# A change to a kernel

A Trainium2 kernel in Tile. Each change is traced through the code before it is run; then its result is given, and at the end why.

## The inputs

From the reference program:

~~~python
kernel_name = 'mk_cond_seq_d2_seqx_r2_03b7c5'
~~~

The reference program's inputs, by name, type and shape:

~~~text
x: float32 [32, 128, 512]
cond_1024: float32 [32, 512]
mask_BxS_bf0: bool [32, 128]
L0_cond_W_ada: float32 [512, 512]
L0_cond_b_ada: float32 [512]
L0_cond_ln1_g: float32 [512]
L0_cond_ln1_b: float32 [512]
L0_cond_Wqkv: float32 [3072, 512]
L0_cond_qn_g: float32 [64]
L0_cond_qn_b: float32 [64]
L0_cond_kn_g: float32 [64]
L0_cond_kn_b: float32 [64]
L0_cond_Wout: float32 [512, 1024]
L0_cond_mlp_g: float32 [512]
L0_cond_mlp_b: float32 [512]
L0_cond_Wgate: float32 [8, 512]
L0_cond_fc1s: float32 [8, 2048, 512]
L0_cond_b1s: float32 [8, 2048]
L0_cond_fc2s: float32 [8, 512, 2048]
L0_cond_b2s: float32 [8, 512]
L1_cond_w_adaln1: float32 [1024, 512]
L1_cond_b_adaln1: float32 [1024]
L1_cond_w_adaln2: float32 [1024, 512]
L1_cond_b_adaln2: float32 [1024]
L1_cond_wq: float32 [512, 512]
L1_cond_bq: float32 [512]
L1_cond_wk: float32 [512, 512]
L1_cond_bk: float32 [512]
L1_cond_wv: float32 [512, 512]
L1_cond_bv: float32 [512]
L1_cond_wo: float32 [512, 512]
L1_cond_bo: float32 [512]
L1_cond_w1: float32 [2048, 512]
L1_cond_b1: float32 [2048]
L1_cond_w2: float32 [512, 2048]
L1_cond_b2: float32 [512]
~~~

## The kernel

This version passes the check below. Parts that the changes do not touch are left out, as marked.

~~~python
import math
from contextlib import ExitStack
import concourse.bass as bass
import concourse.tile as tile
from concourse import mybir
from concourse.masks import make_identity
from concourse._compat import with_exitstack
F32 = mybir.dt.float32
BF16 = mybir.dt.bfloat16
I32 = mybir.dt.int32
U8 = mybir.dt.uint8
AF = mybir.ActivationFunctionType
ALU = mybir.AluOpType
AX = mybir.AxisListType
PSUM = bass.MemoryType.PSUM
DRAM = bass.MemoryType.DRAM
P = 128
S = 128
D = 512
DC = D // P
H0, HD0 = 16, 64
H1, HD1 = 16, 32
E, DD = 8, 2048
MLP = 2048
EPS = 1e-5
# ... lines 26 to 35 left out
PE, DVE, ACT, POOL, SP = "PE", "DVE", "ACT", "POOL", "SP"
ENGINES = (PE, DVE, ACT, POOL, SP)
class Buf:
    __slots__ = ("cls", "shape", "dtype", "name", "tile", "left", "end", "writers", "readers")
    def __init__(self, cls, shape, dtype, name, tile=None):
        self.cls, self.shape, self.dtype, self.name, self.tile = cls, shape, dtype, name, tile
        self.left, self.end = 0, 0.0
        self.writers, self.readers = {}, {}
    @property
    def t(self):
        if self.tile is None:
            self.tile = self.cls.pool.tile(self.shape, self.dtype, tag=self.cls.name, name=self.name)
        return self.tile
class Slots:
    def __init__(self, pool, name, n):
        self.pool, self.name = pool, name
        self.free = [0.0] * n
class Op:
    __slots__ = ("alts", "prio", "job", "keep", "deps", "n", "ready", "next", "bufs", "lat", "done", "table", "seq")
class Sched:
    WAIT = {PE: 0.30, DVE: 0.16, ACT: 0.16, POOL: 0.25, SP: 0.1}
    def __init__(self, window):
        self.ops, self.window = [], window
    def op(self, eng, us, fn, w=(), r=(), prio=0.0, job=0, keep=0, lat=0.0, table=None, also=()):
        o = Op()
        o.alts = {eng: (us, fn)}
        for e, u, f in also:
            o.alts[e] = (u, f)
        o.prio, o.job, o.keep, o.lat, o.table = prio, job, keep, lat, table
        o.deps, o.next, o.ready, o.done, o.seq = set(), [], 0.0, False, len(self.ops)
        o.bufs = []
        for accesses, writes in ((r, False), (w, True)):
            for a in accesses:
                b, part = a if isinstance(a, tuple) else (a, None)
                if b not in o.bufs:
                    o.bufs.append(b)
                if part is None:
                    hit = [x for s in b.writers.values() for x in s]
                    if writes:
                        hit += [x for s in b.readers.values() for x in s]
                else:
                    hit = b.writers.get(part, []) + b.writers.get(None, [])
                    if writes:
                        hit = hit + b.readers.get(part, []) + b.readers.get(None, [])
                o.deps.update(hit)
                if writes:
                    if part is None:
                        b.writers, b.readers = {None: [o]}, {}
                    else:
                        b.writers[part] = [o]
                        b.readers[part] = []
                else:
                    b.readers.setdefault(part, []).append(o)
        o.deps.discard(o)
        for b in o.bufs:
            b.left += 1
        o.n = len(o.deps)
        for d in o.deps:
            d.next.append(o)
        self.ops.append(o)
        return o
    def run(self):
# ... lines 98 to 107 left out
        table = None
        live = set()
# ... lines 110 to 133 left out
        while left:
            best = None
            for e in ENGINES:
# ... lines 137 to 139 left out
                for o in cand[e]:
# ... lines 141 to 144 left out
                    us = o.alts[e][0]
# ... lines 146 to 151 left out
                if pick is not None:
                    _, o, at, us = pick
# ... lines 154 to 159 left out
            _, e, o, at, us = best
            for a in o.alts:
                cand[a].remove(o)
            for b in o.bufs:
                if b.cls is not None and b.tile is None:
                    b.cls.free.sort()
                    k = max(i for i, f in enumerate(b.cls.free) if f <= at)
                    b.cls.free.pop(k)
                    b.t
            o.alts[e][1]()
            o.done = True
            left -= 1
            end = at + us
            plan.append((e, at, us, o.prio))
            free[e] = end
            if e == ACT and o.table is not None:
                table = o.table
            for b in o.bufs:
                b.left -= 1
                b.end = max(b.end, end + o.lat)
                if b.left == 0 and b.cls is not None:
                    b.cls.free.append(b.end + 0.2)
            for x in o.next:
                x.n -= 1
                wait = 0.0 if (len(x.alts) == 1 and e in x.alts and not o.lat) else self.WAIT[e]
                x.ready = max(x.ready, end + o.lat + wait)
                if x.n == 0 and x.job in live:
                    offer(x)
            jobs[o.job] -= 1
            while front < len(order) and jobs[order[front]] == 0:
                front += 1
# ... lines 191 to 206 stand in the diff
        for g in list(active):
            if next(g, "end") == "end":
                active.remove(g)
@with_exitstack
def tile_kernel(ctx: ExitStack, tc: tile.TileContext, x, condT, mask, cols, w_ada, wqkv, wout, wgate,
                fc1, fc2, b2s, w_adaln1, w_adaln2, wq, wk, wv, wo, w1, w2, bo, b2, out):
    nc = tc.nc
    NB = x.shape[0]
    NT = NB * S
    KCAP = NT // E
    NH = KCAP // P
    GW = D + E
    const = ctx.enter_context(tc.tile_pool(name="const", bufs=1))
    dram = ctx.enter_context(tc.tile_pool(name="dram", bufs=1, space=DRAM))
    wpool = ctx.enter_context(tc.tile_pool(name="wpool", bufs=12))
    tok = dram.tile([NT, GW], F32, name="tok")
    acc = dram.tile([NT, D], F32, name="acc")
    def load_w(src, k0, n0, name):
        t = wpool.tile([P, 4, 512], F32, tag="w", name=name)
        nc.sync.dma_start(
            t, src[k0 : k0 + 512, n0 : n0 + 512].rearrange("(k p) n -> p k n", p=P)
        )
        return t
    ident = const.tile([P, P], F32, name="ident")
    make_identity(nc, ident)
    ones = const.tile([P, P], BF16, name="ones")
# ... lines 233 to 248 left out
    def col(name, i=0):
        return prm[:, COL[name] + i : COL[name] + i + 1]
    cT = const.tile([P, DC, NB], F32, name="cT")
    nc.sync.dma_start(cT, condT.rearrange("(k p) b -> p k b", p=P))
    wada_t = load_w(w_ada, 0, 0, "wada")
    wg = const.tile([P, DC, E], F32, name="wg")
    nc.sync.dma_start(wg, wgate.rearrange("(k p) e -> p k e", p=P))
    hshift = const.tile([P, DC, NB], F32, name="hshift")
    ss1 = const.tile([P, 8, NB], F32, name="ss1")
    ss2 = const.tile([P, 8, NB], F32, name="ss2")
    g_all = const.tile([P, NB, E], F32, name="g_all")
    idx = const.tile([P, E, NH], I32, name="idx")
    def rsqrt(pool, v, tag):
        shape = list(v.shape)
        y = pool.tile(shape, F32, tag=tag + "y", name=tag + "y")
        t = pool.tile(shape, F32, tag=tag + "t", name=tag + "t")
        nc.vector.tensor_scalar(y.bitcast(I32), v.bitcast(I32), -0.5, float(0x5F3759DF), ALU.mult, ALU.add)
        for _ in range(4):
            nc.vector.scalar_tensor_tensor(t, y, -0.5, y, ALU.mult, ALU.mult)
            nc.vector.tensor_tensor(t, t, v, ALU.mult)
            nc.vector.scalar_tensor_tensor(y, t, 1.5, y, ALU.add, ALU.mult)
        return y
    def layernorm(pool, src, dst):
        st = pool.tile([P, 6], F32, tag="ln_st", name="ln_st")
        nc.vector.bn_stats(st, src)
        mv = pool.tile([P, 2], F32, tag="ln_mv", name="ln_mv")
        nc.vector.bn_aggr(mv, st)
        v = pool.tile([P, 1], F32, tag="ln_v", name="ln_v")
        nc.vector.tensor_scalar(v, mv[:, 1:2], EPS, None, ALU.add)
        r = rsqrt(pool, v, "ln_")
        nc.vector.tensor_scalar(dst, src, mv[:, 0:1], r, ALU.subtract, ALU.mult)
    def transpose4(dst, src):
        for c in range(4):
            nc.tensor.transpose(dst[:, c * P : (c + 1) * P], src[:, c * P : (c + 1) * P], ident)
# ... lines 283 to 432 stand in the diff
    def load_expert(e):
        f1, f2 = [], []
        for j in range(4):
            f1.append(load_w(fc1[e], 0, j * 512, f"fc1_{e}_{j}"))
            f2.append(load_w(fc2[e], j * 512, 0, f"fc2_{e}_{j}"))
        ew[e] = (f1, f2)
    load_expert(0)
    with ExitStack() as rt:
        rp = rt.enter_context(tc.tile_pool(name="route", bufs=1))
        r2 = rt.enter_context(tc.tile_pool(name="route2", bufs=2))
        ps_r = rt.enter_context(tc.tile_pool(name="routeps", bufs=2, space=PSUM))
        ps_a = rt.enter_context(tc.tile_pool(name="adaps", bufs=2, space=PSUM))
        def adaln():
            for n, (ss, nm) in enumerate(((ss1, "b_adaln1"), (ss2, "b_adaln2"))):
                for c in range(8):
                    pa = ps_a.tile([P, 512], F32, tag="pa", name=f"pad_{n}_{c}")
                    for k in range(DC):
                        nc.tensor.matmul(pa[:, :NB], wad_t[2 * n + c // 4][:, k, (c % 4) * P : (c % 4 + 1) * P],
                                         cT[:, k, :], start=(k == 0), stop=(k == DC - 1))
                    nc.vector.tensor_scalar(ss[:, c, :], pa[:, :NB], col(nm, c), 1.0 if c < 4 else 0.0,
                                            ALU.add, ALU.add)
        adaln()
        def per_expert(a):
            return a.unsqueeze(1).to_broadcast([P, NB, E])
        def count(m, name):
            c = r2.tile([P, E], BF16, tag="cnt", name=name)
            with nc.allow_low_precision(reason="whole numbers up to 32"):
                nc.vector.tensor_reduce(c, m.rearrange("p b e -> p e b"), AX.X, ALU.add)
            pc = ps_r.tile([P, 512], F32, tag="pr", name=name + "p")
# ... lines 462 to 465 left out
        for bit in range(29, -1, -1):
            cand = r2.tile([P, E], I32, tag="cand", name=f"cand_{bit}")
            nc.vector.tensor_scalar(cand, thr, 1 << bit, None, ALU.bitwise_or)
            ge = r2.tile([P, NB, E], BF16, tag="cmp", name=f"cmp_{bit}")
            nc.vector.tensor_tensor(ge, g_all, per_expert(cand.bitcast(F32)), ALU.is_ge)
            pc = count(ge, f"cn_{bit}")
            keep = r2.tile([P, E], I32, tag="keep", name=f"keep_{bit}")
# ... lines 473 to 475 left out
        def prefix(m, name):
# ... lines 477 to 485 left out
            pp = ps_r.tile([P, 512], F32, tag="pr", name=name + "p")
            pv = pp[:, : NB * E]
# ... lines 488 to 496 left out
        first = rp.tile([P, NB, E], BF16, name="first")
# ... lines 498 to 521 left out
        for e in range(E):
            oh = r2.tile([P, NB, P], BF16, tag="oh", name=f"oh_{e}")
# ... lines 524 to 527 left out
            pi = ps_r.tile([P, 512], F32, tag="pr", name=f"pi_{e}")
# ... lines 529 to 531 left out
            pv = pi[:, : NH * 2].rearrange("p (h two) -> p h two", two=2)
            row = r2.tile([P, NH], F32, tag="row", name=f"row_{e}")
# ... lines 534 to 536 left out
    with ExitStack() as mo:
        ep = mo.enter_context(tc.tile_pool(name="moe", bufs=2))
        gp = mo.enter_context(tc.tile_pool(name="moeg", bufs=2 * NH))
        sml = mo.enter_context(tc.tile_pool(name="moesml", bufs=4))
        ps_acc = mo.enter_context(tc.tile_pool(name="moeacc", bufs=1, space=PSUM))
        ps_h = mo.enter_context(tc.tile_pool(name="moeh", bufs=2, space=PSUM))
        ps_tr = mo.enter_context(tc.tile_pool(name="moetr", bufs=2, space=PSUM))
# ... lines 544 to 553 left out
        def normed(e):
            gT = ep.tile([P, DC, KCAP], F32, tag="gT", name=f"gT_{e}")
            gTs[e] = gT
            for h in range(NH):
                xn = ep.tile([P, D], F32, tag="xn", name=f"xn_{e}_{h}")
                layernorm(sml, xgs[e][h][:, :D], xn)
                tp = ps_tr.tile([P, 512], F32, tag="tr", name=f"tpg_{e}_{h}")
                transpose4(tp, xn)
                for c in range(DC):
                    nc.vector.tensor_scalar(gT[:, c, h * P : (h + 1) * P], tp[:, c * P : (c + 1) * P],
                                            col("mlp_g", c), col("mlp_b", c), ALU.mult, ALU.add)
                yield
        def expert(e):
# ... lines 567 to 582 left out
            for c in range(NC):
# ... lines 584 to 588 left out
                                     start=(c == 0), stop=(c == NC - 1))
                yield
            for h in range(NH):
                y = ep.tile([P, D], F32, tag="y", name=f"y_{e}_{h}", bufs=4)
                nc.vector.tensor_tensor(y, ya[h], b2t, ALU.add)
                nc.vector.tensor_scalar(y, y, xgs[e][h][:, D + e : D + e + 1], None, ALU.mult)
                nc.gpsimd.indirect_dma_start(
                    out=acc[:, :], out_offset=bass.IndirectOffsetOnAxis(ap=idx[:, e, h : h + 1], axis=0),
                    in_=y, in_offset=None, compute_op=ALU.add,
                )
        gather(0)
        run_all(normed(0))
        for e in range(E):
            if e + 1 < E:
                load_expert(e + 1)
                gather(e + 1)
            else:
                l1w["q"], l1w["k"], l1w["v"], l1w["o"] = (
                    load_w(w, 0, 0, f"w{n}") for n, w in (("q", wq), ("k", wk), ("v", wv), ("o", wo))
                )
                l1w["1"] = [load_w(w1, 0, j * 512, f"w1_{j}") for j in range(4)]
                l1w["2"] = [load_w(w2, j * 512, 0, f"w2_{j}") for j in range(4)]
            run_all(expert(e), normed(e + 1) if e + 1 < E else None)
    GB = 2
    NG = NB // GB
# ... lines 614 to 639 stand in the diff
        nc.sync.dma_start(b2_t, b2.partition_broadcast(P))
        mk = cp.tile([P, NT // 4], I32, name="mk")
        nc.sync.dma_start(mk, mask.partition_broadcast(P))
        mk8 = mk.bitcast(U8)
        z = cp.tile([P, NB], F32, name="z")
        nc.vector.tensor_reduce(z, mk8.rearrange("p (b s) -> p b s", s=S), AX.X, ALU.add)
        nc.vector.tensor_scalar(z, z, -1.0, float(S), ALU.mult, ALU.add)
        nc.vector.tensor_scalar(z, z, 1.0, None, ALU.min)
        zr = cp.tile([P, NB], F32, name="zr")
        nc.vector.reciprocal(zr, z)
        nc.vector.tensor_tensor(z, z, zr, ALU.mult)
        bvb = cp.tile([P, DC, P], F32, name="bvb")
        for c in range(DC):
            nc.vector.tensor_copy(bvb[:, c, :], col("bv", c).to_broadcast([P, P]))
        pb0 = psp.tile([P, D], F32, tag="ps", name="pb0")
        for c in range(DC):
# ... lines 656 to 687 stand in the diff
                    xn.t, s.t, mv.t[:, 2 * i : 2 * i + 1], y.t[:, i : i + 1], ALU.subtract, ALU.mult),
                    w=[xn], r=[s, mv, y], prio=pr, job=job)
                sch.op(PE, 4 * TR, lambda tp=tp, xn=xn: transpose4(tp.t, xn.t), w=[tp], r=[xn], prio=pr, job=job)
                for c in range(DC):
                    def ev(e, tp=tp, c=c, i=i):
                        o_, x_ = dst[c // 2].t[:, c % 2, (off + i) * S : (off + i + 1) * S], tp.t[:, c * P : (c + 1) * P]
                        b = b0 + off + i
                        sc_, sh_ = ss[:, c, b : b + 1], ss[:, 4 + c, b : b + 1]
                        if e == DVE:
                            nc.vector.tensor_scalar(o_, x_, sc_, sh_, ALU.mult, ALU.add)
                        else:
                            nc.scalar.activation(o_, x_, AF.Identity, bias=sh_, scale=sc_)
                    sch.op(DVE, dve_us(P, 2), lambda ev=ev: ev(DVE), also=[(ACT, act_us(P, 2), lambda ev=ev: ev(ACT))],
                           w=[(dst[c // 2], (c % 2, off + i))], r=[tp], prio=pr, job=job)
        def group(g):
            b0 = g * GB
            pr = g * 1000.0
            x2 = [row(f"x2_{g}_{i}") for i in range(GB)]
            for i in range(GB):
                sch.op(SP, 0.06, lambda i=i: nc.sync.dma_start(x2[i].t, acc[(b0 + i) * S : (b0 + i + 1) * S, :]),
                       w=[x2[i]], lat=3.0, prio=pr, job=g)
            nT = [row(f"nT_{g}_{j}", (P, 2, GT)) for j in range(2)]
            norm_T(x2, nT, ss1, b0, f"a1_{g}", pr - 820, g)
            qT = [row(f"qT_{g}_{j}", (P, 2, GT)) for j in range(2)]
            kT = [row(f"kT_{g}_{j}", (P, 2, GT)) for j in range(2)]
            for dst, w_, bn in ((qT, "q", "bq"), (kT, "k", "bk")):
                for c in range(DC):
                    pq = bank(f"p{w_}_{g}_{c}", (P, GT))
# ... lines 716 to 720 left out
                    sch.op(DVE, dve_us(GT, 1), lambda pq=pq, dst=dst, bn=bn, c=c: nc.vector.tensor_scalar(
                        dst[c // 2].t[:, c % 2, :], pq.t, col(bn, c), None, ALU.add),
                        also=[(ACT, act_us(GT, 1), lambda pq=pq, dst=dst, bn=bn, c=c: nc.scalar.activation(
# ... lines 724 to 726 left out
            for i in range(GB):
                pv = bank(f"pv_{g}_{i}")
# ... lines 729 to 733 left out
                sch.op(ACT, act_us(D), lambda pv=pv, i=i: nc.scalar.copy(v[i].t, pv.t),
                       also=[(DVE, dve_us(D), lambda pv=pv, i=i: nc.vector.tensor_copy(v[i].t, pv.t))],
                       w=[v[i]], r=[pv], prio=pr - 820 + 10, job=g)
            sm_scale = 1.0 / math.sqrt(HD1)
            x3 = [row(f"x3_{g}_{i}") for i in range(GB)]
            for i in range(GB):
                b = b0 + i
                pa = pr + 100 + 30 * i
# ... lines 742 to 747 left out
                po = bank(f"po_{g}_{i}")
                rsum = sml(f"rsum_{g}_{i}", H1)
                scs = [bank(f"sc_{g}_{i}_{r}", (P, 4, S)) for r in range(4)]
                for t in range(4):
                    def quad(t=t, scs=scs, bs=bs):
                        for r in range(4):
                            rs = slice(r * 32, r * 32 + 32)
# ... lines 755 to 757 left out
                for r in range(4):
                    sm, nm, pe = row(f"sm_{g}_{i}_{r}", (P, 4, S)), sml(f"nm_{g}_{i}_{r}", 4), row(f"pe_{g}_{i}_{r}", (P, 4, S))
# ... lines 760 to 766 left out
                    for t in range(4):
                        h = 4 * t + r
                        sch.op(ACT, 0.5, lambda sm=sm, nm=nm, pe=pe, t=t, h=h, rsum=rsum: nc.scalar.activation(
                            pe.t[:, t, :], sm.t[:, t, :], AF.Exp, bias=nm.t[:, t : t + 1], scale=sm_scale,
                            accum_out=rsum.t[:, h : h + 1]),
# ... lines 772 to 779 left out
                    def pv4(pT=pT, po=po, i=i, r=r):
                        for t in range(4):
                            h = 4 * t + r
                            nc.tensor.matmul(po.t[:, h * HD1 : (h + 1) * HD1], pT.t[:, t, :],
                                             v[i].t[:, h * HD1 : (h + 1) * HD1], start=True, stop=True)
# ... lines 785 to 895 left out
~~~

## The check

Each version is built for the chip and then run in the instruction-level simulator with its race detector on. The run must end, and the outputs must be finite and agree with the reference within bounds. A version can fail by a data race, a semaphore race, a deadlock, NaN or inf, wrong values, a read of memory that it has not written, or a refusal by the build. The simulator fills memory that was never written with NaN and refuses most reads of bytes that still belong to an earlier tile. Tile gives a tile its slot at its first write; tiles of one tag take their slots in the order in which the code first writes them, while other ready work may be reordered; a deadlock over slots is found when the kernel is built.

## Change 1, to the kernel above

~~~diff
--- before.py
+++ after.py
@@ -191,16 +191,62 @@
             if front < len(order):
                 admit()
         return plan
-def interleave(gens, lag):
-    waiting, active, since = list(gens), [], lag
-    while waiting or active:
-        if waiting and (not active or since >= lag):
-            active.append(waiting.pop(0))
-            since = 0
-        for g in list(active):
-            if next(g, "end") == "end":
-                active.remove(g)
-        since += 1
+def mm_us(n, count=1):
+    return count * 2 * max(2 * n / 2400 + 0.0025, 0.11)
+TR = 0.11
+def dve_us(n, ptrs=0, half=False):
+    return 0.15 + n / (1920 if half else 960) + 0.06 * ptrs
+def act_us(n, ptrs=0):
+    return 0.19 + n / 1200 + 0.093 * ptrs
+def pool_us(n):
+    return 0.2 + n / 550
+class Stage:
+    def __init__(self, nc, ctx, tc, name, window, rows=44, smls=24):
+        self.nc, self.sch = nc, Sched(window=window)
+        rowp = ctx.enter_context(tc.tile_pool(name=name + "rows", bufs=rows))
+        smlp = ctx.enter_context(tc.tile_pool(name=name + "sml", bufs=smls))
+        self.psp = ctx.enter_context(tc.tile_pool(name=name + "ps", bufs=8, space=PSUM))
+        self.rows, self.smls, self.banks = Slots(rowp, "row", rows), Slots(smlp, "sml", smls), Slots(self.psp, "ps", 8)
+    def row(self, name, shape=(P, D)):
+        return Buf(self.rows, list(shape), F32, name)
+    def sml(self, name, n):
+        return Buf(self.smls, [P, n], F32, name)
+    def bank(self, name, shape=(P, D)):
+        return Buf(self.banks, list(shape), F32, name)
+    def stands(self, t):
+        return Buf(None, None, None, None, tile=t)
+    def newton(self, v, n, name, pr, job):
+        nc, sch = self.nc, self.sch
+        y, t = self.sml(name + "y", n), self.sml(name + "t", n)
+        us = dve_us(n)
+        sch.op(DVE, us, lambda: nc.vector.tensor_scalar(
+            y.t.bitcast(I32), v.t.bitcast(I32), -0.5, float(0x5F3759DF), ALU.mult, ALU.add),
+            w=[y], r=[v], prio=pr, job=job)
+        for _ in range(3):
+            sch.op(DVE, us, lambda: nc.vector.scalar_tensor_tensor(t.t, y.t, -0.5, y.t, ALU.mult, ALU.mult),
+                   w=[t], r=[y], prio=pr, job=job)
+            sch.op(DVE, us, lambda: nc.vector.tensor_tensor(t.t, t.t, v.t, ALU.mult),
+                   w=[t], r=[t, v], prio=pr, job=job)
+            sch.op(DVE, us, lambda: nc.vector.scalar_tensor_tensor(y.t, t.t, 1.5, y.t, ALU.add, ALU.mult),
+                   w=[y], r=[t, y], prio=pr, job=job)
+        return y
+    def normed(self, srcs, name, pr, job):
+        nc, sch, n = self.nc, self.sch, len(srcs)
+        mv, v = self.sml(name + "mv", 2 * n), self.sml(name + "v", n)
+        for i, s in enumerate(srcs):
+            st = self.sml(f"{name}st{i}", 6)
+            sch.op(DVE, dve_us(D), lambda st=st, s=s: nc.vector.bn_stats(st.t, s.t), w=[st], r=[s], prio=pr, job=job)
+            sch.op(DVE, 0.17, lambda st=st, i=i: nc.vector.bn_aggr(mv.t[:, 2 * i : 2 * i + 2], st.t),
+                   w=[(mv, i)], r=[st], prio=pr, job=job)
+        sch.op(DVE, 0.15, lambda: nc.vector.tensor_scalar(
+            v.t, mv.t.rearrange("p (n two) -> p n two", two=2)[:, :, 1], EPS, None, ALU.add),
+            w=[v], r=[mv], prio=pr, job=job)
+        return mv, self.newton(v, n, name, pr, job)
+    def copy(self, out, src, n, dst, pr, job, part=None, first=ACT):
+        nc = self.nc
+        ways = {ACT: (ACT, act_us(n), lambda: nc.scalar.copy(out(), src())),
+                DVE: (DVE, dve_us(n), lambda: nc.vector.tensor_copy(out(), src()))}
+        return ways[first], [ways[ACT if first == DVE else DVE]]
 def run_all(*gens):
     active = [g for g in gens if g is not None]
     while active:
@@ -283,150 +329,213 @@
     def bcast(a, n):
         return a.unsqueeze(2).to_broadcast([a.shape[0], a.shape[1], n])
     with ExitStack() as l0:
-        xpool = l0.enter_context(tc.tile_pool(name="xpool", bufs=4))
-        xts = {}
+        st = Stage(nc, l0, tc, "l0", window=3, rows=46, smls=40)
+        sch, row, sml, bank, stands = st.sch, st.row, st.sml, st.bank, st.stands
+        sm_scale = 1.0 / math.sqrt(HD0)
+        wqkv_t, wout_t = {}, {}
+        wq_b = {}
+        x_b = {}
         def load_x(b):
-            if b < NB:
-                xts[b] = xpool.tile([P, D], F32, tag="x", name=f"x_{b}")
-                nc.sync.dma_start(xts[b], x[b])
+            x_b[b] = row(f"x_{b}")
+            sch.op(SP, 0.06, lambda b=b: nc.sync.dma_start(x_b[b].t, x[b]), w=[x_b[b]], lat=3.0, prio=b * 100 - 190,
+                   job=b // 2)
         load_x(0)
         load_x(1)
-        wqkv_t = [load_w(wqkv, 0, j * 512, f"wqkv_{j}") for j in range(6)]
-        wout_t = [load_w(wout, k * 512, 0, f"wout_{k}") for k in range(2)]
-        big = l0.enter_context(tc.tile_pool(name="l0big", bufs=2))
-        mid = l0.enter_context(tc.tile_pool(name="l0mid", bufs=3))
-        sml = l0.enter_context(tc.tile_pool(name="l0sml", bufs=4))
-        ps_mm = l0.enter_context(tc.tile_pool(name="l0mm", bufs=2, space=PSUM))
-        ps_sc = l0.enter_context(tc.tile_pool(name="l0sc", bufs=2, space=PSUM))
-        ps_tr = l0.enter_context(tc.tile_pool(name="l0tr", bufs=2, space=PSUM))
-        ps_o = l0.enter_context(tc.tile_pool(name="l0o", bufs=2, space=PSUM))
-        sT = sml.tile([P, DC, NB], F32, tag="sT", name="sT", bufs=1)
-        nc.scalar.activation(sT, cT, AF.Silu)
+        hs_b = stands(hshift)
+        for i, j in enumerate((4, 5, 0, 1, 2, 3)):
+            wqkv_t[j] = wpool.tile([P, 4, 512], F32, tag="w", name=f"wqkv_{j}")
+            wq_b[j] = stands(wqkv_t[j])
+            sch.op(SP, 0.06, lambda j=j: nc.sync.dma_start(
+                wqkv_t[j], wqkv[0:512, j * 512 : (j + 1) * 512].rearrange("(k p) n -> p k n", p=P)),
+                w=[wq_b[j]], lat=6.0 + 5.0 * i, prio=-180, job=0)
+        wo_b = []
+        for k in range(2):
+            wout_t[k] = wpool.tile([P, 4, 512], F32, tag="w", name=f"wout_{k}")
+            wo_b.append(stands(wout_t[k]))
+            sch.op(SP, 0.06, lambda k=k: nc.sync.dma_start(
+                wout_t[k], wout[k * 512 : (k + 1) * 512, :].rearrange("(k p) n -> p k n", p=P)),
+                w=[wo_b[k]], lat=40.0, prio=-170, job=0)
+        for j in range(4):
+            wm = sml(f"wm_{j}", 32)
+            wv_ = wqkv_t[j].rearrange("p k (h d) -> p (k h) d", d=HD0)
+            sch.op(DVE, 2.3, lambda wm=wm, wv_=wv_: nc.vector.tensor_reduce(wm.t, wv_, AX.X, ALU.add),
+                   w=[wm], r=[wq_b[j]], prio=-100, job=0)
+            sch.op(DVE, 0.2, lambda wm=wm: nc.vector.tensor_scalar(wm.t, wm.t, 1.0 / HD0, None, ALU.mult),
+                   w=[wm], r=[wm], prio=-100, job=0)
+            sch.op(DVE, 2.3, lambda wm=wm, wv_=wv_: nc.vector.tensor_tensor(wv_, wv_, bcast(wm.t, HD0), ALU.subtract),
+                   w=[wq_b[j]], r=[wq_b[j], wm], prio=-100, job=0)
+        sT = row("sT", (P, DC, NB))
+        sch.op(ACT, 0.5, lambda: nc.scalar.activation(sT.t, cT, AF.Silu), w=[sT], prio=-120, job=0, table="silu")
+        ada_b = stands(wada_t)
+        sch.op(SP, 0.01, lambda: None, w=[ada_b], lat=9.0, prio=-300, job=0)
         for c in range(DC):
-            pa = ps_tr.tile([P, 512], F32, tag="tr", name=f"pa_{c}")
-            for k in range(DC):
-                nc.tensor.matmul(pa[:, :NB], wada_t[:, k, c * P : (c + 1) * P], sT[:, k, :],
-                                 start=(k == 0), stop=(k == DC - 1))
-            nc.vector.tensor_scalar(hshift[:, c, :], pa[:, :NB], col("b_ada", c), col("ln1_b", c), ALU.add, ALU.add)
-        def l0_batch(b):
-            load_x(b + 2)
-            xt = xts[b]
-            xn = mid.tile([P, D], F32, tag="xn", name=f"xn_{b}", bufs=2)
-            layernorm(sml, xt, xn)
-            tp = ps_tr.tile([P, 512], F32, tag="tr", name=f"tpx_{b}")
-            transpose4(tp, xn)
-            hT = mid.tile([P, DC, S], F32, tag="hT", name=f"hT_{b}", bufs=2)
+            pa = bank(f"pa_{c}")
+            def ada(pa=pa, c=c):
+                for k in range(DC):
+                    nc.tensor.matmul(pa.t[:, :NB], wada_t[:, k, c * P : (c + 1) * P], sT.t[:, k, :],
+                                     start=(k == 0), stop=(k == DC - 1))
+            sch.op(PE, mm_us(NB, DC), ada, w=[pa], r=[sT, ada_b], prio=-110, job=0)
+            sch.op(DVE, 0.25, lambda pa=pa, c=c: nc.vector.tensor_scalar(
+                hshift[:, c, :], pa.t[:, :NB], col("b_ada", c), col("ln1_b", c), ALU.add, ALU.add),
+                w=[(hs_b, c)], r=[pa], prio=-110, job=0)
+        def pair(g):
+            job, b0 = g, 2 * g
+            prn = b0 * 100 - 130
+            if g:
+                load_x(b0)
+                load_x(b0 + 1)
+            xs = [x_b[b0], x_b[b0 + 1]]
+            mv, y = st.normed(xs, f"n1_{g}", prn, job)
+            lg = sml(f"lg_{g}", 2 * E)
+            for i in range(2):
+                batch(b0 + i, i, job, mv, y, lg)
+            pg = b0 * 100 + 150
+            gm, gs = sml(f"gm_{g}", 2), sml(f"gs_{g}", 2)
+            lv = lambda a: a.rearrange("p (n e) -> p n e", e=E)
+            sch.op(DVE, 0.17, lambda: nc.vector.tensor_reduce(gm.t, lv(lg.t), AX.X, ALU.max), w=[gm], r=[lg], prio=pg, job=job)
+            sch.op(DVE, 0.17, lambda: nc.vector.tensor_tensor(lv(lg.t), lv(lg.t), bcast(gm.t, E), ALU.subtract),
+                   w=[lg], r=[lg, gm], prio=pg, job=job)
+            sch.op(ACT, 0.25, lambda: nc.scalar.activation(lg.t, lg.t, AF.Exp), w=[lg], r=[lg], prio=pg, job=job, table="exp")
+            sch.op(DVE, 0.17, lambda: nc.vector.tensor_reduce(gs.t, lv(lg.t), AX.X, ALU.add), w=[gs], r=[lg], prio=pg, job=job)
+            sch.op(DVE, 0.17, lambda: nc.vector.reciprocal(gs.t, gs.t), w=[gs], r=[gs], prio=pg, job=job)
+            gb = stands(None)
+            sch.op(DVE, 0.17, lambda: nc.vector.tensor_tensor(
+                g_all[:, b0 : b0 + 2, :], lv(lg.t), bcast(gs.t, E), ALU.mult), w=[gb], r=[lg, gs], prio=pg, job=job)
+            sch.op(SP, 0.06, lambda: nc.sync.dma_start(
+                tok[b0 * S : (b0 + 2) * S, D:].rearrange("(b p) e -> p b e", p=P), g_all[:, b0 : b0 + 2, :]),
+                r=[gb], lat=3.0, prio=pg, job=job)
+        def batch(b, i, job, mv, y, lg):
+            pb = b * 100.0
+            prn = pb - 130
+            xt = x_b[b]
+            xn, tx, hT = row(f"xn_{b}"), bank(f"tpx_{b}"), row(f"hT_{b}", (P, DC, S))
+            sch.op(DVE, dve_us(D, 2, True), lambda: nc.vector.tensor_scalar(
+                xn.t, xt.t, mv.t[:, 2 * i : 2 * i + 1], y.t[:, i : i + 1], ALU.subtract, ALU.mult),
+                w=[xn], r=[xt, mv, y], prio=prn, job=job)
+            sch.op(PE, 4 * TR, lambda: transpose4(tx.t, xn.t), w=[tx], r=[xn], prio=prn, job=job)
             for c in range(DC):
-                nc.vector.tensor_scalar(hT[:, c, :], tp[:, c * P : (c + 1) * P], col("ln1_g", c),
-                                        hshift[:, c, b : b + 1], ALU.mult, ALU.add)
-            yield
-            qk = big.tile([P, 2 * H0, HD0], F32, tag="qk", name=f"qk_{b}")
-            v = big.tile([P, H0 * HD0], F32, tag="v", name=f"v_{b}")
-            mean = sml.tile([P, 2 * H0], F32, tag="mean", name=f"mean_{b}")
-            var = sml.tile([P, 2 * H0], F32, tag="var", name=f"var_{b}")
-            for j in range(6):
-                pq = ps_mm.tile([P, 512], F32, tag="mm", name=f"pq_{b}_{j}")
+                def ev(e, c=c):
+                    o_, x_ = hT.t[:, c, :], tx.t[:, c * P : (c + 1) * P]
+                    if e == DVE:
+                        nc.vector.tensor_scalar(o_, x_, col("ln1_g", c), hshift[:, c, b : b + 1], ALU.mult, ALU.add)
+                    else:
+                        nc.scalar.activation(o_, x_, AF.Identity, bias=hshift[:, c, b : b + 1], scale=col("ln1_g", c))
+                sch.op(DVE, dve_us(P, 2), lambda ev=ev: ev(DVE), also=[(ACT, act_us(P, 2), lambda ev=ev: ev(ACT))],
+                       w=[(hT, c)], r=[tx, hs_b], prio=prn, job=job)
+            pp = pb - 50
+            v = [row(f"v_{b}_{j}") for j in range(2)]
+            qk = [row(f"qk_{b}_{j}", (P, 8, HD0)) for j in range(4)]
+            var = sml(f"var_{b}", 2 * H0)
+            for n, j in enumerate((4, 5, 0, 2, 1, 3)):
+                pq = bank(f"pq_{b}_{j}")
                 for k in range(DC):
-                    nc.tensor.matmul(pq, hT[:, k, :], wqkv_t[j][:, k, :], start=(k == 0), stop=(k == DC - 1))
-                if j < 4:
-                    hs = slice(j * 8, (j + 1) * 8)
-                    pv = pq.rearrange("p (h d) -> p h d", d=HD0)
-                    nc.vector.tensor_reduce(mean[:, hs], pv, AX.X, ALU.add)
-                    nc.vector.tensor_scalar(mean[:, hs], mean[:, hs], 1.0 / HD0, None, ALU.mult)
-                    nc.vector.tensor_tensor(qk[:, hs, :], pv, bcast(mean[:, hs], HD0), ALU.subtract)
-                    sq = mid.tile([P, 8, HD0], F32, tag="sq", name=f"sq_{b}_{j}", bufs=2)
-                    nc.scalar.activation(sq, qk[:, hs, :], AF.Square)
-                    nc.vector.tensor_reduce(var[:, hs], sq, AX.X, ALU.add)
-                else:
-                    nc.scalar.copy(v[:, (j - 4) * 512 : (j - 3) * 512], pq)
-                yield
-            nc.vector.tensor_scalar(var, var, 1.0 / HD0, EPS, ALU.mult, ALU.add)
-            rstd = rsqrt(sml, var, "qk_")
-            for j in range(4):
-                hs = slice(j * 8, (j + 1) * 8)
-                nc.gpsimd.tensor_tensor(qk[:, hs, :], qk[:, hs, :], bcast(rstd[:, hs], HD0), ALU.mult)
-            yield
-            qkT = big.tile([P, 2, H0 // 2, S], F32, tag="qkT", name=f"qkT_{b}")
-            qkf = qk.rearrange("p h d -> p (h d)")
-            for j in range(4):
-                tp = ps_tr.tile([P, 512], F32, tag="tr", name=f"tpq_{b}_{j}")
-                transpose4(tp, qkf[:, j * 512 : (j + 1) * 512])
-                dst = qkT[:, j // 2, (j % 2) * 4 : (j % 2) * 4 + 4, :].rearrange("p h s -> p (h s)")
-                if j < 2:
-                    nc.scalar.activation(dst, tp, AF.Identity, bias=col("qn_b"), scale=col("qn_g"))
-                else:
-                    nc.vector.tensor_scalar(dst, tp, col("kn_g"), col("kn_b"), ALU.mult, ALU.add)
-                yield
-            o = mid.tile([P, H0 * HD0], F32, tag="o", name=f"o_{b}", bufs=2)
-            oT = mid.tile([P, 8, S], F32, tag="oT", name=f"oT_{b}", bufs=2)
-            rsum = sml.tile([P, H0], F32, tag="rsum", name=f"rsum_{b}")
-            sm_scale = 1.0 / math.sqrt(HD0)
+                    sch.op(PE, mm_us(D), lambda pq=pq, j=j, k=k: nc.tensor.matmul(
+                        pq.t, hT.t[:, k, :], wqkv_t[j][:, k, :], start=(k == 0), stop=(k == DC - 1)),
+                        w=[pq], r=[(hT, k), wq_b[j]], prio=pp + n, job=job, keep=3)
+                if j >= 4:
+                    a, also = st.copy(lambda j=j: v[j - 4].t, lambda pq=pq: pq.t, D, None, 0, 0)
+                    sch.op(*a, also=also, w=[v[j - 4]], r=[pq], prio=pp + n, job=job)
+                    continue
+                a, also = st.copy(lambda j=j: qk[j].t.rearrange("p h d -> p (h d)"), lambda pq=pq: pq.t, D, None, 0, 0, first=DVE)
+                sch.op(*a, also=also, w=[qk[j]], r=[pq], prio=pp + n, job=job)
+                sq = row(f"sq_{b}_{j}", (P, 8, HD0))
+                sch.op(ACT, act_us(D), lambda sq=sq, j=j: nc.scalar.activation(sq.t, qk[j].t, AF.Square),
+                       w=[sq], r=[qk[j]], prio=pp + n, job=job)
+                sch.op(DVE, dve_us(D), lambda sq=sq, j=j: nc.vector.tensor_reduce(
+                    var.t[:, j * 8 : (j + 1) * 8], sq.t, AX.X, ALU.add), w=[(var, j)], r=[sq], prio=pp + n, job=job)
+            sch.op(DVE, 0.19, lambda: nc.vector.tensor_scalar(var.t, var.t, 1.0 / HD0, EPS, ALU.mult, ALU.add),
+                   w=[var], r=[var], prio=pp + 10, job=job)
+            rs = st.newton(var, 2 * H0, f"qk_{b}", pp + 10, job)
+            qkT = [row(f"qkT_{b}_{j}", (P, 4, S)) for j in range(4)]
+            for j in (0, 2, 1, 3):
+                def mul(e, j=j):
+                    e.tensor_tensor(qk[j].t, qk[j].t, bcast(rs.t[:, j * 8 : (j + 1) * 8], HD0), ALU.mult)
+                sch.op(POOL, pool_us(D), lambda mul=mul: mul(nc.gpsimd), also=[(DVE, dve_us(D), lambda mul=mul: mul(nc.vector))],
+                       w=[qk[j]], r=[qk[j], rs], prio=pp + 12 + j % 2, job=job)
+                tq = bank(f"tpq_{b}_{j}")
+                sch.op(PE, 4 * TR, lambda tq=tq, j=j: transpose4(tq.t, qk[j].t.rearrange("p h d -> p (h d)")),
+                       w=[tq], r=[qk[j]], prio=pb + 10 + j % 2, job=job)
+                def ev(e, tq=tq, j=j):
+                    nm = "qn" if j < 2 else "kn"
+                    o_ = qkT[j].t.rearrange("p h s -> p (h s)")
+                    if e == DVE:
+                        nc.vector.tensor_scalar(o_, tq.t, col(nm + "_g"), col(nm + "_b"), ALU.mult, ALU.add)
+                    else:
+                        nc.scalar.activation(o_, tq.t, AF.Identity, bias=col(nm + "_b"), scale=col(nm + "_g"))
+                sch.op(DVE, dve_us(D, 2), lambda ev=ev: ev(DVE), also=[(ACT, act_us(D, 2), lambda ev=ev: ev(ACT))],
+                       w=[qkT[j]], r=[tq], prio=pb + 10 + j % 2, job=job)
+            rsum = sml(f"rsum_{b}", H0)
+            oT = [row(f"oT_{b}_{i}", (P, 4, S)) for i in range(2)]
             for half in range(2):
-                po = ps_o.tile([P, 512], F32, tag="o", name=f"po_{b}_{half}")
+                pa = pb + 20 + half * 10
+                po = bank(f"po_{b}_{half}")
+                scs = [bank(f"sc_{b}_{half}_{r}", (P, 4, S)) for r in range(2)]
+                def pairs(scs=scs, half=half):
+                    for t in range(4):
+                        for r in range(2):
+                            rg = slice(r * 64, r * 64 + 64)
+                            nc.tensor.matmul(scs[r].t[:, t, :], qkT[half].t[rg, t, :], qkT[2 + half].t[rg, t, :],
+                                             start=True, stop=True)
+                sch.op(PE, mm_us(S, 5), pairs, w=scs, r=[qkT[half], qkT[2 + half]], prio=pa + 1, job=job)
                 for r in range(2):
-                    sc = ps_sc.tile([P, 4, S], F32, tag="sc", name=f"sc_{b}_{half}_{r}")
-                    for t in range(4):
-                        pr = half * 4 + t
-                        nc.tensor.matmul(sc[:, t, :], qkT[r * 64 : r * 64 + 64, 0, pr, :],
-                                         qkT[r * 64 : r * 64 + 64, 1, pr, :], start=True, stop=True)
-                    nm = sml.tile([P, 4], F32, tag="nm", name=f"nm_{b}_{half}_{r}")
-                    nc.vector.tensor_reduce(nm, sc, AX.X, ALU.max)
-                    nc.vector.tensor_scalar(nm, nm, -sm_scale, None, ALU.mult)
-                    pe = mid.tile([P, 4, S], F32, tag="pe", name=f"pe_{b}_{half}_{r}")
+                    nm, pe = sml(f"nm_{b}_{half}_{r}", 4), row(f"pe_{b}_{half}_{r}", (P, 4, S))
+                    sc = scs[r]
+                    sch.op(DVE, dve_us(D), lambda sc=sc, nm=nm: nc.vector.tensor_reduce(nm.t, sc.t, AX.X, ALU.max),
+                           w=[nm], r=[sc], prio=pa + 2, job=job)
+                    sch.op(DVE, 0.16, lambda nm=nm: nc.vector.tensor_scalar(nm.t, nm.t, -sm_scale, None, ALU.mult),
+                           w=[nm], r=[nm], prio=pa + 2, job=job)
                     for t in range(4):
                         h = 2 * (half * 4 + t) + r
-                        nc.scalar.activation(pe[:, t, :], sc[:, t, :], AF.Exp, bias=nm[:, t : t + 1],
-                                             scale=sm_scale, accum_out=rsum[:, h : h + 1])
-                    yield
-                    tp = ps_tr.tile([P, 512], F32, tag="tr", name=f"tpp_{b}_{half}_{r}")
-                    transpose4(tp, pe.rearrange("p t s -> p (t s)"))
-                    pT = mid.tile([P, 4, S], F32, tag="pT", name=f"pT_{b}_{half}_{r}")
-                    if r == 0:
-                        nc.scalar.copy(pT.rearrange("p t s -> p (t s)"), tp)
-                    else:
-                        nc.vector.tensor_copy(pT.rearrange("p t s -> p (t s)"), tp)
-                    for t in range(4):
-                        h = 2 * (half * 4 + t) + r
-                        ho = h - half * 8
-                        nc.tensor.matmul(po[:, ho * HD0 : (ho + 1) * HD0], pT[:, t, :],
-                                         v[:, h * HD0 : (h + 1) * HD0], start=True, stop=True)
-                    yield
-                hs = slice(half * 8, half * 8 + 8)
-                ri = sml.tile([P, 8], F32, tag="ri", name=f"ri_{b}_{half}")
-                nc.vector.reciprocal(ri, rsum[:, hs])
-                oh = o[:, half * 512 : (half + 1) * 512]
-                nc.vector.tensor_tensor(oh.rearrange("p (h d) -> p h d", d=HD0),
-                                        po.rearrange("p (h d) -> p h d", d=HD0), bcast(ri, HD0), ALU.mult)
-                tp = ps_tr.tile([P, 512], F32, tag="tr", name=f"tpo_{b}_{half}")
-                transpose4(tp, oh)
-                nc.scalar.copy(oT[:, half * 4 : half * 4 + 4, :].rearrange("p c s -> p (c s)"), tp)
-                yield
-            pw = ps_mm.tile([P, 512], F32, tag="mm", name=f"pw_{b}")
+                        sch.op(ACT, 0.45, lambda sc=sc, nm=nm, pe=pe, t=t, h=h: nc.scalar.activation(
+                            pe.t[:, t, :], sc.t[:, t, :], AF.Exp, bias=nm.t[:, t : t + 1], scale=sm_scale,
+                            accum_out=rsum.t[:, h : h + 1]),
+                            w=[(pe, t), (rsum, h)], r=[sc, nm], prio=pa + 3, job=job, table="exp")
+                    tp, pT = bank(f"tpp_{b}_{half}_{r}"), row(f"pT_{b}_{half}_{r}", (P, 4, S))
+                    sch.op(PE, 4 * TR, lambda tp=tp, pe=pe: transpose4(tp.t, pe.t.rearrange("p t s -> p (t s)")),
+                           w=[tp], r=[pe], prio=pa + 4, job=job)
+                    a, also = st.copy(lambda pT=pT: pT.t.rearrange("p t s -> p (t s)"), lambda tp=tp: tp.t, D, None, 0, 0)
+                    sch.op(*a, also=also, w=[pT], r=[tp], prio=pa + 4, job=job)
+                    def pv4(pT=pT, po=po, half=half, r=r):
+                        for t in range(4):
+                            ho = 2 * t + r
+                            nc.tensor.matmul(po.t[:, ho * HD0 : (ho + 1) * HD0], pT.t[:, t, :],
+                                             v[half].t[:, ho * HD0 : (ho + 1) * HD0], start=True, stop=True)
+                    sch.op(PE, mm_us(HD0, 4), pv4, w=[po], r=[pT, v[half]], prio=pa + 5, job=job)
+                ri, o = sml(f"ri_{b}_{half}", 8), row(f"o_{b}_{half}", (P, 8, HD0))
+                sch.op(DVE, 0.17, lambda ri=ri, half=half: nc.vector.reciprocal(ri.t, rsum.t[:, half * 8 : half * 8 + 8]),
+                       w=[ri], r=[(rsum, half * 8 + h) for h in range(8)], prio=pa + 6, job=job)
+                sch.op(DVE, dve_us(D), lambda ri=ri, o=o, po=po: nc.vector.tensor_tensor(
+                    o.t, po.t.rearrange("p (h d) -> p h d", d=HD0), bcast(ri.t, HD0), ALU.mult),
+                    w=[o], r=[ri, po], prio=pa + 6, job=job)
+                tp = bank(f"tpo_{b}_{half}")
+                sch.op(PE, 4 * TR, lambda tp=tp, o=o: transpose4(tp.t, o.t.rearrange("p h d -> p (h d)")),
+                       w=[tp], r=[o], prio=pa + 7, job=job)
+                a, also = st.copy(lambda half=half: oT[half].t.rearrange("p c s -> p (c s)"), lambda tp=tp: tp.t, D, None, 0, 0)
+                sch.op(*a, also=also, w=[oT[half]], r=[tp], prio=pa + 7, job=job)
+            pw = bank(f"pw_{b}")
             for k in range(8):
-                nc.tensor.matmul(pw, oT[:, k, :], wout_t[k // 4][:, k % 4, :], start=(k == 0), stop=(k == 7))
-            x1 = mid.tile([P, GW], F32, tag="x1", name=f"x1_{b}")
-            nc.vector.tensor_tensor(x1[:, :D], pw, xt, ALU.add)
-            nc.gpsimd.dma_start(acc[b * S : (b + 1) * S, :], x1[:, :D])
-            yield
-            tp = ps_tr.tile([P, 512], F32, tag="tr", name=f"tp1_{b}")
-            transpose4(tp, x1)
-            x1T = mid.tile([P, DC, S], F32, tag="x1T", name=f"x1T_{b}", bufs=2)
-            nc.vector.tensor_copy(x1T.rearrange("p c s -> p (c s)"), tp)
-            yield
-            pg = ps_tr.tile([P, 512], F32, tag="tr", name=f"pg_{b}")
-            for k in range(DC):
-                nc.tensor.matmul(pg[:, :E], x1T[:, k, :], wg[:, k, :], start=(k == 0), stop=(k == DC - 1))
-            gm = sml.tile([P, 2], F32, tag="gm", name=f"gm_{b}")
-            nc.vector.tensor_reduce(gm[:, 0:1], pg[:, :E], AX.X, ALU.max, negate=True)
-            ge = sml.tile([P, E], F32, tag="ge", name=f"ge_{b}")
-            nc.scalar.activation(ge, pg[:, :E], AF.Exp, bias=gm[:, 0:1], scale=1.0, accum_out=gm[:, 1:2])
-            gi = sml.tile([P, 1], F32, tag="gi", name=f"gi_{b}")
-            nc.vector.reciprocal(gi, gm[:, 1:2])
-            nc.vector.tensor_scalar(g_all[:, b, :], ge, gi, None, ALU.mult)
-            nc.vector.tensor_copy(x1[:, D:], g_all[:, b, :])
-            nc.gpsimd.dma_start(tok[b * S : (b + 1) * S, :], x1)
-            yield
-        interleave([l0_batch(b) for b in range(NB)], 12)
+                sch.op(PE, mm_us(D), lambda k=k: nc.tensor.matmul(
+                    pw.t, oT[k // 4].t[:, k % 4, :], wout_t[k // 4][:, k % 4, :], start=(k == 0), stop=(k == 7)),
+                    w=[pw], r=[oT[k // 4], wo_b[k // 4]], prio=pb + 41, job=job, keep=2)
+            sch.op(DVE, dve_us(D), lambda: nc.vector.tensor_tensor(xt.t, pw.t, xt.t, ALU.add),
+                   w=[xt], r=[xt, pw], prio=pb + 42, job=job)
+            for dst in (acc, tok):
+                sch.op(SP, 0.06, lambda dst=dst: nc.sync.dma_start(dst[b * S : (b + 1) * S, :D], xt.t),
+                       r=[xt], lat=2.5, prio=pb + 42, job=job)
+            t1, x1T, pg = bank(f"tp1_{b}"), row(f"x1T_{b}", (P, DC, S)), bank(f"pg_{b}", (P, E))
+            sch.op(PE, 4 * TR, lambda: transpose4(t1.t, xt.t), w=[t1], r=[xt], prio=pb + 43, job=job)
+            a, also = st.copy(lambda: x1T.t.rearrange("p c s -> p (c s)"), lambda: t1.t, D, None, 0, 0)
+            sch.op(*a, also=also, w=[x1T], r=[t1], prio=pb + 43, job=job)
+            def gate():
+                for k in range(DC):
+                    nc.tensor.matmul(pg.t, x1T.t[:, k, :], wg[:, k, :], start=(k == 0), stop=(k == DC - 1))
+            sch.op(PE, mm_us(E, 4), gate, w=[pg], r=[x1T], prio=pb + 44, job=job)
+            sch.op(DVE, 0.16, lambda: nc.vector.tensor_copy(lg.t[:, i * E : (i + 1) * E], pg.t), w=[(lg, i)], r=[pg],
+                   prio=pb + 44, job=job)
+        for g in range(NB // 2):
+            pair(g)
+        with tc.manual_schedule():
+            sch.run()
     wad_t = [load_w(w_adaln1, 0, j * 512, f"wad1_{j}") for j in range(2)]
     wad_t += [load_w(w_adaln2, 0, j * 512, f"wad2_{j}") for j in range(2)]
     ew = {}
@@ -614,26 +723,8 @@
     GT = GB * S
     with ExitStack() as l1:
         cp = l1.enter_context(tc.tile_pool(name="l1const", bufs=1))
-        rowp = l1.enter_context(tc.tile_pool(name="l1rows", bufs=44))
-        smlp = l1.enter_context(tc.tile_pool(name="l1sml", bufs=24))
-        psp = l1.enter_context(tc.tile_pool(name="l1ps", bufs=8, space=PSUM))
-        rows_, smls, banks = Slots(rowp, "row", 44), Slots(smlp, "sml", 24), Slots(psp, "ps", 8)
-        sch = Sched(window=3)
-        def mm_us(n, count=1):
-            return count * 2 * (max(2 * n, 60) / 2400 + 0.0025)
-        TR = 0.11
-        def dve_us(n, ptrs=0, half=False):
-            return 0.15 + n / (1920 if half else 960) + 0.06 * ptrs
-        def act_us(n, ptrs=0):
-            return 0.19 + n / 1200 + 0.093 * ptrs
-        def row(name, shape=(P, D)):
-            return Buf(rows_, list(shape), F32, name)
-        def sml(name, n):
-            return Buf(smls, [P, n], F32, name)
-        def bank(name, shape=(P, D)):
-            return Buf(banks, list(shape), F32, name)
-        def stands(t):
-            return Buf(None, None, None, None, tile=t)
+        st = Stage(nc, l1, tc, "l1", window=3)
+        sch, row, sml, bank, stands, psp = st.sch, st.row, st.sml, st.bank, st.stands, st.psp
         bo_t = cp.tile([P, D], F32, name="bo_t")
         nc.sync.dma_start(bo_t, bo.partition_broadcast(P))
         b2_t = cp.tile([P, D], F32, name="b2_t")
@@ -656,32 +747,8 @@
             nc.tensor.matmul(pb0, bvb[:, c, :], l1w["o"][:, c, :], start=(c == 0), stop=(c == DC - 1))
         nc.vector.tensor_tensor(bo_t, bo_t, pb0, ALU.add)
         gelus = {}
-        def newton(v, n, name, pr, job):
-            y, t = sml(name + "y", n), sml(name + "t", n)
-            us = dve_us(n)
-            sch.op(DVE, us, lambda: nc.vector.tensor_scalar(
-                y.t.bitcast(I32), v.t.bitcast(I32), -0.5, float(0x5F3759DF), ALU.mult, ALU.add),
-                w=[y], r=[v], prio=pr, job=job)
-            for _ in range(3):
-                sch.op(DVE, us, lambda: nc.vector.scalar_tensor_tensor(t.t, y.t, -0.5, y.t, ALU.mult, ALU.mult),
-                       w=[t], r=[y], prio=pr, job=job)
-                sch.op(DVE, us, lambda: nc.vector.tensor_tensor(t.t, t.t, v.t, ALU.mult),
-                       w=[t], r=[t, v], prio=pr, job=job)
-                sch.op(DVE, us, lambda: nc.vector.scalar_tensor_tensor(y.t, t.t, 1.5, y.t, ALU.add, ALU.mult),
-                       w=[y], r=[t, y], prio=pr, job=job)
-            return y
         def norm_T(srcs, dst, ss, b0, name, pr, job, off=0):
-            n = len(srcs)
-            mv, v = sml(name + "mv", 2 * n), sml(name + "v", n)
-            for i, s in enumerate(srcs):
-                st = sml(f"{name}st{i}", 6)
-                sch.op(DVE, dve_us(D), lambda st=st, s=s: nc.vector.bn_stats(st.t, s.t), w=[st], r=[s], prio=pr, job=job)
-                sch.op(DVE, 0.17, lambda st=st, i=i: nc.vector.bn_aggr(mv.t[:, 2 * i : 2 * i + 2], st.t),
-                       w=[(mv, i)], r=[st], prio=pr, job=job)
-            sch.op(DVE, 0.15, lambda: nc.vector.tensor_scalar(
-                v.t, mv.t.rearrange("p (n two) -> p n two", two=2)[:, :, 1], EPS, None, ALU.add),
-                w=[v], r=[mv], prio=pr, job=job)
-            y = newton(v, n, name, pr, job)
+            mv, y = st.normed(srcs, name, pr, job)
             for i, s in enumerate(srcs):
                 xn, tp = row(f"{name}n{i}"), bank(f"{name}t{i}")
                 sch.op(DVE, dve_us(D, 2, True), lambda xn=xn, s=s, i=i: nc.vector.tensor_scalar(
~~~

### Trace

1. The hunks in order.
   - Hunk 1 removes `interleave`. It adds cost functions, `TR`, and class `Stage` (a pool of `rows` row tiles, `smls` small tiles and 8 PSUM banks, plus `newton`, `normed` and `copy`).
   - Hunk 2 rewrites layer 0 as scheduled operations: `wqkv_t` and `wout_t` in wpool tag "w", centring of four weight tiles, `hshift`, pairs of batches, scores in two banks, `acc`, `tok` and `g_all`.
   - Hunk 3 builds layer 1 from `Stage` and drops the local helpers.
   - Hunk 4 drops the local `newton` and calls `st.normed`.

2. Names. Do the lambdas of layer 0 see the right `row`, `sml` and `st`? They are locals of `tile_kernel`, and later code rebinds them: `row = r2.tile(...)`, `sml = mo.enter_context(...)`, `st = Stage(nc, l1, ...)`. All layer 0 lambdas run in `sch.run()` inside the `l0` block, before any rebinding. In `normed` the local `st` is bound as `st=st`, so it does not collide. Layer 1 rebinds `st, sch, row, sml, bank, psp` before use. Whether left-out layer 1 lines still name `rows_`, `banks` or `newton` cannot be seen. The printed ones do not.

3. Loop variables. `pq=pq, j=j, k=k`, `c=c`, `ev=ev`, `mul=mul` and `tq=tq` are bound as defaults. In `copy`, `out` and `src` are arguments, one closure per call, and callers bind `j`, `pq`, `tp`, `pT` and `half`. Unbound names such as `xn`, `tx`, `hT`, `var`, `rs`, `pw` and `b` are locals of one `batch` call. `gm`, `gs`, `lg` and `b0` are locals of one `pair` call. None is reassigned after capture.

4. Space. With `per_expert`'s comment "whole numbers up to 32", NB is taken as 32. Layer 0: 46 × 2048 = 94,208 bytes of rows (every row shape holds at most 512 floats), and 40 × 128 = 5,120 bytes of small tiles (widest is 32 floats). Sum 99,328. Layer 1, which already fits: 44 × 2048 = 90,112, plus at least 24 × 64 = 1,536, plus `bo_t` 2,048, `b2_t` 2,048, `mk` 4,096, `bvb` 2,048, `z` and `zr` 256. Sum 102,144. Both lie on the same const and wpool. Layer 0 is the smaller, so space closes. PSUM is 8 banks, as the old 2+2+2+2 was.

5. wpool. `wada_t`, six `wqkv` and two `wout` tiles make 9 of 12 slots. The four `wad` loads afterwards need 13, so one waits for an earlier tile's release. Every reader of `wada_t` and `wqkv_t` is emitted in `sch.run()` before those loads, so no cycle forms.

6. Row and bank slots. Could Tile be asked for a slot whose release comes later in program order? `Sched.run` pops a free entry when it first emits an operation on a Buf, and appends it only after `b.left == 0`. So emitted live tiles never exceed 46, 40 and 8, and every releasing access is emitted before the reuse. Tile therefore finds no slot cycle.

7. Could the planner run dry? With window 3, six batches are admitted. A full set of `x` (6), `v` (12) and `qk` (24) is 42 rows, with `hT` (6) making 48, above 46. Greedy filling could in principle starve `qkT`. Priorities run 100 per batch, `hT` frees once six projections are done, and `keep=3` and `keep=2` restrain PSUM starts. The picking lines (137 to 159) are left out, so this stays open and is not a finding.

8. Emission order. Program order decides what Tile sees, so each planner edge matters.
   - `hshift`: written as `(hs_b, c)`, read as whole `hs_b`; the whole-read branch collects every part's writers.
   - `var`: four writes `(var, j)` cover columns 0 to 31; the scaling takes `r=[var], w=[var]`.
   - `mv`: parts 0 and 1, read whole.
   - `lg`: parts 0 and 1 from the two batches, and the max reads `r=[lg]`.
   - `wq_b[j]`: DMA, reduce, subtract in place; matmuls read it after the subtract.
   - `xt`: the in-place add `w=[xt]` also waits for readers `bn_stats` and `xn`; the stores and `t1` read afterwards.
   - `gb = stands(None)`: its class is None, so `.t` is never taken; it only orders `g_all` before its DMA.
   - `ada_b`: an empty lambda, whose real ordering is Tile's on `wada_t`.

9. Softmax sums. First trip, half 0, r 0: h = 0, 2, 4, 6; r 1: 1, 3, 5, 7. Half 1 gives 8 to 15. The reciprocal reads `(rsum, half*8+h)` for eight values, exactly those written. Every `rsum` column is written before it is read.

10. Head layout. Projection j=0,1 is q, 2,3 is k, 4,5 is v. For half 1, t=2, r=1: global head 2(4+2)+1 = 13. `qkT[1]` and `qkT[3]`, chunk 2, partitions 64 to 127 hold heads 12 and 13, so the second. `v[1]` with ho = 5 is head 13. `oT[k//4]` and `wout_t[k//4]` match for k 0 to 7.

11. Score banks. `pairs` alternates row tiles of 64 partitions. The Trainium skill warns that two row tiles writing one bank × quadrant collide. `scs[r]` sends r=0 to one PSUM tile and r=1 to another, each a whole 2 KiB bank (4·128 floats), so different banks. The four `start=True` writes in one bank use disjoint columns and accumulate nothing, so cleared written-bits do no harm. `po` likewise receives eight 64-column products at ho = 2t + r, all distinct.

12. Accumulating groups. `pq` and `pw` are now separate operations, between which other matmuls may be emitted. Could another group's start clear their bits? Each Buf owns its bank until its last access, so an interleaved group sits in another bank. All 4 or 8 matmuls are chained by `w=[pq]` or `w=[pw]`, with start on k=0 first.

13. Operands. The POOL multiply reads `qk` and `rs`, both SBUF. Every PSUM reader is DVE or ACT. `pw + xt` has one PSUM input; `po` times `ri` has one. ACT gets `[P,1]` scale and bias. `wv_` merges k (stride 512) with h (stride 64, 8 of them), a regular view `[P, 32, 64]`, matching `wm` `[P, 32]`.

14. Values. Is centring the weights the same as centring q and k? The head mean of hT·W equals hT times the head mean of W columns, and no bias is added in the old projection, so it is equal up to fp32 rounding. Only j 0 to 3 are centred; v is not. `var` is the sum of squares over 64 plus EPS. Three Newton steps from about 3% error give roughly 2e-3, 5e-6, then rounding. The gate softmax subtracts the max, exponentiates, sums and divides per E-wide group, as before.

15. DRAM. `tok[:, :D]` comes from `xt`. `tok[b0*S:(b0+2)*S, D:]` comes from `g_all[:, b0:b0+2, :]` with row b·128+p, matching. Over 16 pairs all 32 batches are written in both columns. `acc` rows are all stored before later reads and scatter-adds, and Tile orders these accesses on its DRAM tiles.

16. Weighing. No printed line gives a race, an unwritten read or a wrong index. The remaining risk is planner starvation in left-out lines (step 7) and left-out layer 1 names (step 2). The riskiest new access is the alternating row-tile score write, closed by `scs[r].t[:, t, :]` with one bank per row tile. The forecast is a pass.

Verdict before the run: it passes the check (chance of passing: 77 in 100).

### Result

The version passed the check. It also gave the right result on a Trainium2 chip.

## Why change 1 passed

A near version deadlocked:

~~~text
DeadlockException: Deadlock detected!
Tile fc1_0_0_8993 (needed by I-8994, InstDMACopy from kernel.py::272) is waiting for a slot of tag 'w' of pool 'wpool' (bufs=12); all of that tag's slots are held by wad1_0_8985, wad1_1_8987, wad2_0_8989, wad2_1_8991, wout_0_111, wout_1_112, wqkv_0_107, wqkv_1_108, wqkv_2_109, wqkv_3_110, wqkv_4_105, wqkv_5_106.
Tile tpp_0_0_0_482 (needed by I-483, InstMatmult from kernel.py::328) is waiting for a slot of tag 'ps' of pool 'l0ps' (bufs=8); all of that tag's slots are held by sc_0_1_0_435, sc_0_1_1_436, tp1_0_163, tp1_1_171, tp1_2_223, tp1_3_231, tp1_4_456, tp1_5_464.
[cut]
~~~

From that version to this one:

~~~diff
--- before.py
+++ after.py
@@ -409,12 +409,12 @@
             prn = pb - 130
             xt = x_b[b]
-            xn, tp, hT = row(f"xn_{b}"), bank(f"tpx_{b}"), row(f"hT_{b}", (P, DC, S))
+            xn, tx, hT = row(f"xn_{b}"), bank(f"tpx_{b}"), row(f"hT_{b}", (P, DC, S))
             sch.op(DVE, dve_us(D, 2, True), lambda: nc.vector.tensor_scalar(
                 xn.t, xt.t, mv.t[:, 2 * i : 2 * i + 1], y.t[:, i : i + 1], ALU.subtract, ALU.mult),
                 w=[xn], r=[xt, mv, y], prio=prn, job=job)
-            sch.op(PE, 4 * TR, lambda: transpose4(tp.t, xn.t), w=[tp], r=[xn], prio=prn, job=job)
+            sch.op(PE, 4 * TR, lambda: transpose4(tx.t, xn.t), w=[tx], r=[xn], prio=prn, job=job)
             for c in range(DC):
                 def ev(e, c=c):
-                    o_, x_ = hT.t[:, c, :], tp.t[:, c * P : (c + 1) * P]
+                    o_, x_ = hT.t[:, c, :], tx.t[:, c * P : (c + 1) * P]
                     if e == DVE:
                         nc.vector.tensor_scalar(o_, x_, col("ln1_g", c), hshift[:, c, b : b + 1], ALU.mult, ALU.add)
@@ -422,5 +422,5 @@
                         nc.scalar.activation(o_, x_, AF.Identity, bias=hshift[:, c, b : b + 1], scale=col("ln1_g", c))
                 sch.op(DVE, dve_us(P, 2), lambda ev=ev: ev(DVE), also=[(ACT, act_us(P, 2), lambda ev=ev: ev(ACT))],
-                       w=[(hT, c)], r=[tp, hs_b], prio=prn, job=job)
+                       w=[(hT, c)], r=[tx, hs_b], prio=prn, job=job)
             pp = pb - 50
             v = [row(f"v_{b}_{j}") for j in range(2)]
@@ -523,8 +523,8 @@
                 sch.op(SP, 0.06, lambda dst=dst: nc.sync.dma_start(dst[b * S : (b + 1) * S, :D], xt.t),
                        r=[xt], lat=2.5, prio=pb + 42, job=job)
-            tp, x1T, pg = bank(f"tp1_{b}"), row(f"x1T_{b}", (P, DC, S)), bank(f"pg_{b}", (P, E))
-            sch.op(PE, 4 * TR, lambda: transpose4(tp.t, xt.t), w=[tp], r=[xt], prio=pb + 43, job=job)
-            a, also = st.copy(lambda: x1T.t.rearrange("p c s -> p (c s)"), lambda: tp.t, D, None, 0, 0)
-            sch.op(*a, also=also, w=[x1T], r=[tp], prio=pb + 43, job=job)
+            t1, x1T, pg = bank(f"tp1_{b}"), row(f"x1T_{b}", (P, DC, S)), bank(f"pg_{b}", (P, E))
+            sch.op(PE, 4 * TR, lambda: transpose4(t1.t, xt.t), w=[t1], r=[xt], prio=pb + 43, job=job)
+            a, also = st.copy(lambda: x1T.t.rearrange("p c s -> p (c s)"), lambda: t1.t, D, None, 0, 0)
+            sch.op(*a, also=also, w=[x1T], r=[t1], prio=pb + 43, job=job)
             def gate():
                 for k in range(DC):
~~~

The fragile place is `batch`, where a lambda that does not bind a name looks it up only inside `sch.run()`. Python's closure rule and the printed lines of `Sched.run` decide the case.

In the near version `lambda: transpose4(tp.t, xn.t)` and the read in `ev` meant the last `tp`, `bank(f"tp1_{b}")`, because the attention loops and the gate part rebind it. The lists `w=[tp]` and `r=[tp, hs_b]` were evaluated at once, so the planner booked and later freed `tpx_{b}`. The emitted transpose first wrote `tp1_{b}` instead and took a bank that `Slots` never counted. That bank stays held until the copy into `x1T`, near the end of the batch.

The message shows it: `tp1_0` to `tp1_5` plus `sc_0_1_0` and `sc_0_1_1` hold all 8 banks of `l0ps`, and `tpp_0_0_0` waits. Its 12 "w" slots are full too; `fc1_0_0` likely waits only because layer 0, stuck, cannot release the `wqkv` and `wout` tiles.

Here `tx` and `t1` are each assigned once per call, so the `transpose4(tx.t, xn.t)` that runs writes the Buf named in `w=[tx]`, and the count of 8 is true.

The trace in hindsight. The forecast was right. Step 3 decided it: captured names such as `tx` are not reassigned after capture. Step 6 rests on that, since its limit holds only if each lambda touches the Bufs that its operation lists; it does not say so.

One false detail, in step 4: "`per_expert`'s comment". The text is the `reason` argument in `count`. The byte sums recount to 99,328 and 102,144.

Steps 2 and 7 rested on left-out lines, and NB = 32 was inferred. The pass settles that neither a missing layer 1 name nor planner starvation stopped this build. The trace named no second fault.

To carry over. When straight code becomes lambdas that a planner runs later, check that each name left unbound in them is assigned once in its function. Otherwise the buffer listed in `w=` or `r=` and the buffer touched can differ, and the slot count is wrong.
